# A change to a kernel

A Trainium2 kernel in Tile for eight cores. Each change is traced through the code before it is run; then its result is given, and at the end why.

## The inputs

From the reference program:

~~~python
kernel_name = 'mk_decoder_postln_d1_seqx_r4_8a495b'
~~~

The reference program's inputs, by name, type and shape, before any split over the cores:

~~~text
x: bfloat16 [4, 512, 256]
ctx_1024: bfloat16 [4, 1601, 256]
L0_attn_in_proj_w: bfloat16 [768, 256]
L0_attn_in_proj_b: bfloat16 [768]
L0_attn_out_proj_w: bfloat16 [256, 512]
L0_attn_out_proj_b: bfloat16 [256]
L0_attn_dyn_w: bfloat16 [240, 256]
L0_attn_dyn_b: bfloat16 [240]
L0_xattn_w_q: bfloat16 [256, 1024]
L0_xattn_w_kv: bfloat16 [256, 2048]
L0_xattn_w_out: bfloat16 [1024, 256]
L0_xattn_b_out: bfloat16 [256]
L0_ffn_Wg: bfloat16 [256, 8]
L0_ffn_W1: bfloat16 [8, 256, 512]
L0_ffn_b1: bfloat16 [8, 512]
L0_ffn_W2: bfloat16 [8, 512, 256]
L0_ffn_b2: bfloat16 [8, 256]
~~~

## The kernel

This version passes the check below.

~~~python
import concourse.bass as bass
import concourse.tile as tile
from concourse import mybir
from concourse.masks import make_identity
from concourse.kernels.custom_comms.mesh import tile_mesh_allgather_device
F32 = mybir.dt.float32
BF = mybir.dt.bfloat16
AF = mybir.ActivationFunctionType
ALU = mybir.AluOpType
AX = mybir.AxisListType
PSUM = bass.MemoryType.PSUM
EPS = 1e-5
L_MIN = 1e-15
L_MAX = 1e15
NK = 1601
NKT = 13
GROUPS = [[0, 1], [2, 3]]
UNITS = [(0, 0), (0, 1), (1, 1), (1, 0)]
ORDER = [(q, o, g) for q in range(2) for o, g in ((0, 0), (1, 0), (1, 1), (0, 1))]
ALL = [list(range(8))]
def input_shard_spec():
    return {
        "x": (None, "hbm", None),
        "ctx_1024": (("core_a", "core_b"), None, None),
    }
def kernel(tc, ins, outs):
    nc = tc.nc
    with (
        tc.tile_pool(name="const", bufs=1) as cp,
        tc.tile_pool(name="work", bufs=2) as wp,
        tc.tile_pool(name="pt", bufs=5) as pp,
        tc.tile_pool(name="ht", bufs=4) as hp_,
        tc.tile_pool(name="psS", bufs=2, space=PSUM) as psS,
        tc.tile_pool(name="psO", bufs=1, space=PSUM) as psO,
        tc.tile_pool(name="psM", bufs=2, space=PSUM) as psM,
    ):
        with tc.manual_schedule(engines={mybir.EngineType.PE, mybir.EngineType.SP, mybir.EngineType.Pool}):
            body(tc, nc, ins, outs, cp, wp, pp, hp_, psS, psO, psM)
def body(tc, nc, ins, outs, cp, wp, pp, hp_, psS, psO, psM):
    out = outs[0]
    x = ins["x"]
    ctx = ins["ctx_1024"]
    act = nc.scalar.copy
    dve = nc.vector.tensor_copy
    ident = cp.tile([128, 128], BF, name="ident")
    make_identity(nc, ident[:])
    ones0 = cp.tile([128, 128], BF, name="ones0")
    nc.vector.memset(ones0[:], 0.0)
    nc.vector.memset(ones0[0:1, :], 1.0)
    wsrc = cp.tile([128, 512], BF, name="wsrc")
    nc.vector.memset(wsrc[:], 0.0)
    brow = cp.tile([128, 1584], BF, name="brow")
    nc.vector.memset(brow[:], 0.0)
    epst = cp.tile([128, 1], F32, name="epst")
    nc.vector.memset(epst[:], EPS)
    p_pool = nc.gpsimd.partition_id()
    xT = cp.tile([128, 2, 1024], BF, name="xT")
    xTo = cp.tile([128, 2, 256], BF, name="xTo")
    xo = cp.tile([128, 2, 256], BF, name="xo")
    wiT = cp.tile([128, 2, 768], BF, name="wiT")
    dyT = cp.tile([128, 2, 304], BF, name="dyT")
    woT = cp.tile([128, 4, 256], BF, name="woT")
    cT = cp.tile([128, 2, 1616], BF, name="cT")
    dysel = cp.tile([64, 256], BF, name="dysel")
    clast = cp.tile([1, 256], BF, name="clast")
    wo = cp.tile([128, 2, 512], BF, name="wo")
    wop = cp.tile([128, 2, 512], BF, name="wop")
    bvp = cp.tile([128, 2], BF, name="bvp")
    wkv = cp.tile([128, 2, 1024], BF, name="wkv")
    wq = cp.tile([128, 2, 512], BF, name="wq")
    wout = cp.tile([128, 8, 256], BF, name="wout")
    wg = cp.tile([128, 2, 8], BF, name="wg")
    w1 = cp.tile([128, 2, 8, 512], BF, name="w1")
    w2 = cp.tile([128, 4, 8, 256], BF, name="w2")
    b1n = cp.tile([32, 128], BF, name="b1n")
    b2 = cp.tile([128, 256], BF, name="b2")
    dw = ins["L0_attn_dyn_w"]
    db = ins["L0_attn_dyn_b"]
    bi = ins["L0_attn_in_proj_b"]
    p_act = nc.scalar.partition_id()
    t_act = p_act // 2
    h_act = p_act % 2
    wkvv = ins["L0_xattn_w_kv"][:, :].rearrange("(k p) (a h c) -> p k a h c", p=128, a=2, h=2)
    for k in range(2):
        nc.scalar.dma_start(wkv[:, k, 0:512], wkvv[:, k, 0, bass.ds(h_act, 1), :])
    nc.scalar.dma_start(xo[:], x[bass.ds(t_act, 1), :, :].rearrange("o (q p) c -> p (o q) c", p=128))
    nc.sync.dma_start_transpose(cT[:, :, 0:1600], ctx[0, 0:1600, :])
    nc.sync.dma_start_transpose(wiT[:], ins["L0_attn_in_proj_w"][:, :])
    nc.sync.dma_start_transpose(xT[:], x[:, :, :].flatten_outer_dims())
    nc.scalar.dma_start(dysel[:], dw[:, :].rearrange("(h k) c -> h k c", k=15)[:, bass.ds(7 - t_act, 4), :])
    nc.scalar.dma_start(brow[0:1, 0:768], bi[:].unsqueeze(0))
    nc.scalar.dma_start(brow[0:1, 768:1008], db[:].unsqueeze(0))
    nc.scalar.dma_start(
        brow[0:1, 1008:1072].rearrange("p (h k) -> p h k", k=4),
        db[:].rearrange("(h k) -> h k", k=15)[:, bass.ds(7 - t_act, 4)].unsqueeze(0),
    )
    nc.sync.dma_start_transpose(dyT[:, :, 0:240], dw[:, :])
    nc.scalar.dma_start(bvp[:], bi[512:768].rearrange("(c p) -> p c", p=128))
    for k in range(2):
        nc.scalar.dma_start(wkv[:, k, 512:1024], wkvv[:, k, 1, bass.ds(h_act, 1), :])
    nc.scalar.dma_start(wo[:], ins["L0_attn_out_proj_w"][:, :].rearrange("(a p) c -> p a c", p=128))
    nc.scalar.preload_act_table_set("natural_log_exp_and_others")
    nc.sync.dma_start(clast[:], ctx[0, 1600:1601, :])
    nc.sync.dma_start(brow[0:1, 1072:1328], ins["L0_attn_out_proj_b"][:].unsqueeze(0))
    nc.sync.dma_start(brow[0:1, 1328:1584], ins["L0_xattn_b_out"][:].unsqueeze(0))
    h_sp = nc.sync.partition_id() % 2
    wqv = ins["L0_xattn_w_q"][:, :].rearrange("(k p) (h c) -> p k h c", p=128, h=2)
    for k in range(2):
        nc.sync.dma_start(wq[:, k, :], wqv[:, k, bass.ds(h_sp, 1), :])
    woutv = ins["L0_xattn_w_out"][:, :].rearrange("(g k p) c -> p g k c", p=128, g=2)
    nc.sync.dma_start(wout[:, 0:4, :], woutv[:, bass.ds(h_sp, 1), :, :].rearrange("p g k c -> p (g k) c"))
    nc.sync.dma_start(wout[:, 4:8, :], woutv[:, bass.ds(1 - h_sp, 1), :, :].rearrange("p g k c -> p (g k) c"))
    for a in range(2):
        for g in range(2):
            nc.gpsimd.tensor_copy(
                wop[:, a, g * 256 : (g + 1) * 256].rearrange("p (d h) -> p d h", h=16),
                wo[:, a, g * 256 : (g + 1) * 256].rearrange("p (h d) -> p d h", d=16),
            )
    iota8 = cp.tile([128, 8], F32, name="iota8")
    nc.gpsimd.iota(iota8[:], pattern=[[1, 8]], base=0, channel_multiplier=0, allow_small_or_imprecise_dtypes=True)
    vaug = cp.tile([128, NKT, 8, 65], BF, name="vaug")
    nc.gpsimd.memset(vaug[:, 12], 0.0)
    nc.gpsimd.memset(vaug[:, :, :, 64:65], 1.0)
    PR = []
    for i in range(2):
        t = cp.tile([128, 512], BF, name=f"PR{i}")
        nc.gpsimd.memset(t[:], 0.0)
        PR.append(t)
    nc.gpsimd.memset(b2[:], 0.0)
    def ffn_loads():
        nc.sync.dma_start(wg[:], ins["L0_ffn_Wg"][:, :].rearrange("(k p) c -> p k c", p=128))
        nc.sync.dma_start(b1n[:], ins["L0_ffn_b1"][:, :].rearrange("e (k p) -> (e k) p", p=128))
        nc.sync.dma_start(b2[0:8, :], ins["L0_ffn_b2"][:, :])
        for e in range(0, 8, 2):
            for i in range(2):
                nc.sync.dma_start(w1[:, :, e + i, :], ins["L0_ffn_W1"][e + i].rearrange("(k p) h -> p k h", p=128))
            for i in range(2):
                nc.sync.dma_start(w2[:, :, e + i, :], ins["L0_ffn_W2"][e + i].rearrange("(k p) d -> p k d", p=128))
    ffn_loads()
    def transpose(o, i):
        nc.tensor.transpose(o, i, ident[0 : i.shape[0], 0 : i.shape[0]])
    def mtile():
        return psM.tile([128, 512], F32, name="m")
    def mtileb():
        return psM.tile([128, 1024], BF, name="m")
    mm = nc.tensor.matmul
    def warm(n, w=512):
        ps = mtile()
        for i in range(n):
            mm(ps[:, 0:w], ones0[:], wsrc[:, 0:w], start=True, stop=True)
    vTo = cp.tile([128, 2, 256], BF, name="vTo")
    bvf = cp.tile([128, 2], F32, name="bvf")
    lg = [cp.tile([128, 19, 16], F32, name=f"lg{q}") for q in range(2)]
    qd = [cp.tile([128, 16, 16], BF, name=f"qd{q}") for q in range(2)]
    kvd = [cp.tile([128, 4, 2, 16, 16], BF, name=f"kvd{q}") for q in range(2)]
    W = [cp.tile([128, 2, 4, 16], BF, name=f"W{q}") for q in range(2)]
    prods = {}
    x1 = [cp.tile([128, 256], F32, name=f"x1_{q}") for q in range(2)]
    x1T = {(q, o): cp.tile([128, 256], BF, name=f"x1T{q}{o}") for q in range(2) for o in range(2)}
    QT = {u: cp.tile([128, 4, 128], BF, name=f"QT{u[0]}{u[1]}") for u in UNITS}
    KT = cp.tile([128, 4, NK], BF, name="KT")
    On = {u: cp.tile([128, 2, 260], BF, name=f"On{u[0]}{u[1]}") for u in UNITS}
    OT = [cp.tile([128, 8, 128], BF, name=f"OT{q}") for q in range(2)]
    rx = [cp.tile([128, 8, 256], BF, name=f"rx{q}") for q in range(2)]
    rO = [[cp.tile([128, 8, 260], BF, name=f"rO{q}{g}") for g in range(2)] for q in range(2)]
    rY = rx
    Op = [cp.tile([128, 2, 260], BF, name=f"Op{q}") for q in range(2)]
    def exchange(dst, src):
        tile_mesh_allgather_device(tc, dst[:], src, "R p f -> S p R f", replica_groups=ALL)
    def partner(r):
        return r[:].rearrange("p (a b) f -> p a b f", b=2)[:, bass.ds(p_pool // 2, 1), bass.ds(1 - p_pool % 2, 1), :]
    def x1_ex(q):
        exchange(rx[q], x1T[q, 0][:])
        nc.gpsimd.tensor_copy(x1T[q, 1][:].rearrange("p (a b f) -> p a b f", a=1, b=1), partner(rx[q]))
    def O_ex(q, g):
        exchange(rO[q][g], On[q, 1][:, g, :])
        nc.gpsimd.tensor_copy(Op[q][:, g, :].rearrange("p (a b f) -> p a b f", a=1, b=1), partner(rO[q][g]))
    def prep1():
        pst = mtileb()
        for k in range(2):
            for pt in range(2):
                transpose(pst[:, (k * 2 + pt) * 128 : (k * 2 + pt + 1) * 128], xo[:, pt, k * 128 : (k + 1) * 128])
        dve(xTo[:], pst[:, 0:512].rearrange("p (k c) -> p k c", k=2))
    def prep2():
        pst = mtileb()
        for k in range(2):
            transpose(pst[:, k * 64 : (k + 1) * 64], dysel[:, k * 128 : (k + 1) * 128])
        dve(dyT[:, :, 240:304], pst[:, 0:128].rearrange("p (k c) -> p k c", k=2))
        dve(bvf[:], bvp[:])
    def prep3():
        pst = mtileb()
        for c in range(4):
            for a in range(2):
                transpose(pst[:, c * 256 + a * 128 : c * 256 + (a + 1) * 128], wop[:, a, c * 128 : (c + 1) * 128])
        dve(woT[:], pst[:].rearrange("p (c e) -> p c e", c=4))
    def prep4():
        pst = mtileb()
        for k in range(2):
            transpose(pst[:, 2 * k : 2 * k + 1], clast[:, k * 128 : (k + 1) * 128])
        dve(cT[:, :, 1600:1601], pst[:, 0:4].rearrange("p (k c) -> p k c", k=2)[:, :, 0:1])
    def vproj_own():
        ps = mtile()
        for c in range(2):
            for k in range(2):
                mm(ps[:, c * 256 : (c + 1) * 256], wiT[:, k, 512 + c * 128 : 640 + c * 128], xTo[:, k, :], start=(c == 0 and k == 0), stop=(k == 1), skip_group_check=True)
        for c in range(2):
            nc.vector.tensor_scalar(vTo[:, c, :], ps[:, c * 256 : (c + 1) * 256], bvf[:, c : c + 1], None, op0=ALU.add)
    def a_q(q, eng):
        ps = mtile()
        for k in range(2):
            mm(ps[:, 0:256], xTo[:, k, q * 128 : (q + 1) * 128], wiT[:, k, 0:256], start=(k == 0), stop=False)
        mm(ps[:, 0:256], ones0[:], brow[:, 0:256], start=False, stop=True)
        eng(qd[q][:].rearrange("p d h -> p h d"), ps[:, 0:256].rearrange("p (h d) -> p h d", d=16))
    def a_kv(q, s, eng):
        ps = mtile()
        mm(ps[:, 256:512], ones0[:], brow[:, 512:768], start=True, stop=False, skip_group_check=True)
        for k in range(2):
            mm(ps[:], xT[:, k, s * 256 + q * 128 : s * 256 + (q + 1) * 128], wiT[:, k, 256:768], start=False, stop=(k == 1), skip_group_check=True)
        eng(kvd[q][:, s].rearrange("p a d h -> p a h d"), ps[:].rearrange("p (a h d) -> p a h d", a=2, d=16))
    def a_lg(q, eng):
        ps = mtile()
        for k in range(2):
            mm(ps[:, 0:304], vTo[:, k, q * 128 : (q + 1) * 128], dyT[:, k, :], start=(k == 0), stop=False)
        mm(ps[:, 0:304], ones0[:], brow[:, 768:1072], start=False, stop=True)
        eng(lg[q][:, 0:15, :].rearrange("p k h -> p h k"), ps[:, 0:240].rearrange("p (h k) -> p h k", k=15))
        eng(lg[q][:, 15:19, :].rearrange("p k h -> p h k"), ps[:, 240:304].rearrange("p (h k) -> p h k", k=4))
    def a_conv_softmax(q):
        l = lg[q]
        mx = wp.tile([128, 16], F32, name="mx")
        nc.vector.tensor_reduce(mx[:], l[:, 0:15, :].rearrange("p k h -> p h k"), axis=AX.X, op=ALU.max)
        nc.vector.tensor_sub(l[:], l[:], mx[:].unsqueeze(1).to_broadcast([128, 19, 16]))
        nc.scalar.activation(l[:], l[:], AF.Exp)
        zc = wp.tile([128, 16], F32, name="zc")
        nc.vector.tensor_reduce(zc[:], l[:, 0:15, :].rearrange("p k h -> p h k"), axis=AX.X, op=ALU.add)
        nc.vector.reciprocal(zc[:], zc[:])
        nc.vector.tensor_mul(W[q][:, 1], l[:, 15:19, :], zc[:].unsqueeze(1).to_broadcast([128, 4, 16]))
    def a_attn(q):
        prod = wp.tile([128, 4, 256], BF, name="prod")
        sc = wp.tile([128, 4, 16], F32, name="sc")
        nc.vector.tensor_mul(
            prod[:],
            kvd[q][:, :, 0].rearrange("p s d h -> p s (d h)"),
            qd[q][:].rearrange("p d h -> p (d h)").unsqueeze(1).to_broadcast([128, 4, 256]),
        )
        nc.vector.tensor_reduce(sc[:], prod[:].rearrange("p s (d h) -> p s h d", h=16), axis=AX.X, op=ALU.add)
        ma = wp.tile([128, 16], F32, name="ma")
        nc.vector.tensor_reduce(ma[:], sc[:].rearrange("p s h -> p h s"), axis=AX.X, op=ALU.max)
        nc.vector.tensor_sub(sc[:], sc[:], ma[:].unsqueeze(1).to_broadcast([128, 4, 16]))
        nc.scalar.activation(sc[:], sc[:], AF.Exp, scale=0.25)
        za = wp.tile([128, 16], F32, name="za")
        nc.vector.tensor_reduce(za[:], sc[:].rearrange("p s h -> p h s"), axis=AX.X, op=ALU.add)
        nc.vector.reciprocal(za[:], za[:])
        nc.vector.tensor_mul(W[q][:, 0], sc[:], za[:].unsqueeze(1).to_broadcast([128, 4, 16]))
    def a_prod(q, g):
        prod = wp.tile([128, 4, 16, 16], BF, name=f"prod2_{g}")
        nc.vector.tensor_mul(prod[:], kvd[q][:, :, 1], W[q][:, g].unsqueeze(2).to_broadcast([128, 4, 16, 16]))
        prods[q, g] = prod
    catT = [cp.tile([128, 4, 128], BF, name=f"catT{q}") for q in range(2)]
    def a_sum(q, g, eng):
        ps = mtile()
        prod = prods[q, g]
        for c in range(2):
            for s in range(4):
                mm(
                    ps[:, c * 128 : (c + 1) * 128],
                    prod[:, s, c * 8 : (c + 1) * 8, :].rearrange("p d h -> p (d h)"),
                    ident[:],
                    start=(c == 0 and s == 0), stop=(s == 3), skip_group_check=True,
                )
        eng(catT[q][:, g * 2 : g * 2 + 2, :], ps[:, 0:256].rearrange("p (c t) -> p c t", c=2))
    def layernorm(y, outs_):
        st = wp.tile([128, 6], F32, name="st")
        mv = wp.tile([128, 2], F32, name="mv")
        rs = wp.tile([128, 1], F32, name="rs")
        nc.vector.bn_stats(st[:], y)
        nc.vector.bn_aggr(mv[:], st[:])
        nc.scalar.activation(rs[:], mv[:, 1:2], AF.Ln, bias=epst[:])
        nc.scalar.activation(rs[:], rs[:], AF.Exp, scale=-0.5)
        for o in outs_:
            nc.vector.tensor_scalar(o, y, mv[:, 0:1], rs[:], op0=ALU.subtract, op1=ALU.mult)
    def a_out(q):
        ps = mtile()
        for c in range(4):
            mm(ps[:, 0:256], catT[q][:, c, :], woT[:, c, :], start=(c == 0), stop=False)
        mm(ps[:, 0:256], ones0[:], brow[:, 1072:1328], start=False, stop=True)
        y = wp.tile([128, 256], F32, name="y1")
        xb = wp.tile([128, 256], BF, name="x1b")
        nc.vector.tensor_add(y[:], ps[:, 0:256], xo[:, q])
        layernorm(y[:], [xb[:], x1[q][:]])
        return xb
    def to_T(dst, src):
        pst = mtileb()
        for k in range(2):
            transpose(pst[:, k * 128 : (k + 1) * 128], src[:, k * 128 : (k + 1) * 128])
        dve(dst, pst[:, 0:256])
    def qproj(u):
        ps = mtile()
        for i in range(4):
            for k in range(2):
                mm(ps[:, i * 128 : (i + 1) * 128], wq[:, k, i * 128 : (i + 1) * 128], x1T[u][:, k * 128 : (k + 1) * 128], start=(i == 0 and k == 0), stop=(k == 1), skip_group_check=True)
        dve(QT[u][:], ps[:].rearrange("p (h t) -> p h t", h=4))
    def kproj(hp, b, eng):
        ps = psS.tile([128, 2, 512], F32, name="s")
        n = 0
        for j in range(2):
            c0 = b * 1024 + j * 512
            m = min(512, NK - c0)
            n += m
            for k in range(2):
                mm(ps[:, j, 0:m], wkv[:, k, hp * 128 : (hp + 1) * 128], cT[:, k, c0 : c0 + m], start=(k == 0), stop=(k == 1))
        eng(KT[:, hp, b * 1024 : b * 1024 + n], ps[:].rearrange("p j c -> p (j c)")[:, 0:n])
    def kproj1(hp, c0):
        n = min(512, NK - c0)
        ps = mtile()
        for k in range(2):
            mm(ps[:, 0:n], wkv[:, k, hp * 128 : (hp + 1) * 128], cT[:, k, c0 : c0 + n], start=(k == 0), stop=(k == 1))
        dve(KT[:, hp, c0 : c0 + n], ps[:, 0:n])
    def vproj(b, eng):
        ps = psS.tile([128, 2, 512], F32, name="s")
        kts = [kt for kt in (2 * b, 2 * b + 1) if kt < NKT]
        n = min(128, NK - kts[0] * 128)
        for j, kt in enumerate(kts):
            for k in range(2):
                mm(ps[0:n, j, :], cT[:, k, kt * 128 : kt * 128 + n], wkv[:, k, 512:1024], start=(k == 0), stop=(k == 1))
        m = len(kts)
        eng(vaug[0:n, kts[0] : kts[0] + m, :, 0:64], ps[0:n, 0:m, :].rearrange("p j (h d) -> p j h d", d=64))
    chunks = []
    for q, o, gi in ORDER:
        u = (q, o)
        grp = GROUPS[gi]
        for hi, hp in enumerate(grp):
            for b in range(3):
                chunks.append((u, gi, [(hp, hi, kt) for kt in range(4 * b, 4 * b + 4)], hi == 0 and b == 0, False))
        chunks.append((u, gi, [(hp, hi, 12) for hi, hp in enumerate(grp)], False, True))
    ptile = {}
    oacc = {}
    def S(g):
        u, gi, items, first, rem = chunks[g]
        n = 65 if rem else 128
        ps = psS.tile([128, 2, 512], F32, name="s")
        for i, (hp, hi, kt) in enumerate(items):
            for j in range(2):
                mm(ps[0:n, j, i * 128 : (i + 1) * 128], KT[64 * j : 64 * j + 64, hp, kt * 128 : kt * 128 + n], QT[u][64 * j : 64 * j + 64, hp, :], start=True, stop=True)
        w = 128 * len(items)
        P = PR[len(oacc) % 2][:].rearrange("p (j w) -> p j w", j=2) if rem else pp.tile([128, 2, 512], BF, name="P")
        nc.scalar.activation(P[0:n, :, 0:w], ps[0:n, :, 0:w], AF.Exp, scale=0.125)
        ptile[g] = P
    def AV(g):
        u, gi, items, first, rem = chunks[g]
        if first:
            oacc[u, gi] = [psO.tile([128, 4, 65], F32, name=f"o{r}") for r in range(2)]
        ot = oacc[u, gi]
        P = ptile[g]
        for i, (hp, hi, kt) in enumerate(items):
            for j in range(2):
                for r in range(2):
                    mm(
                        ot[r][:, hi * 2 + j, :],
                        P[64 * r : 64 * r + 64, j, i * 128 : (i + 1) * 128],
                        vaug[64 * r : 64 * r + 64, kt, hp * 2 + j, :],
                        start=(first and i == 0 and j == 0), stop=rem, skip_group_check=True,
                    )
        if rem:
            osb = wp.tile([128, 4, 65], F32, name="osb")
            rl = wp.tile([128, 4, 1], F32, name="rl")
            dve(osb[:], ot[0][:])
            nc.vector.tensor_add(osb[:], ot[1][:], osb[:])
            nc.vector.reciprocal(rl[:], osb[:, :, 64:65])
            nc.vector.tensor_mul(
                On[u][:, gi, 0:256].rearrange("p (h d) -> p h d", d=64),
                osb[:, :, 0:64],
                rl[:].to_broadcast([128, 4, 64]),
            )
            dve(On[u][:, gi, 256:260], osb[:, :, 64])
    def oT(q, own, g):
        src = On[q, 0] if own else Op[q]
        pst = mtileb()
        for i in range(2):
            transpose(pst[:, i * 128 : (i + 1) * 128], src[:, g, i * 128 : (i + 1) * 128])
        o = (0 if own else 4) + 2 * g
        dve(OT[q][:, o : o + 2, :], pst[:, 0:256].rearrange("p (h t) -> p h t", t=128))
    b1T = cp.tile([128, 32], F32, name="b1T")
    x2T = [cp.tile([128, 256], BF, name=f"x2T{q}") for q in range(2)]
    x2 = [cp.tile([128, 256], F32, name=f"x2_{q}") for q in range(2)]
    score = [cp.tile([128, 8], F32, name=f"score{q}") for q in range(2)]
    scb = [cp.tile([128, 128], BF, name=f"scb{q}") for q in range(2)]
    acc = [cp.tile([128, 256], F32, name=f"acc{q}") for q in range(2)]
    yo = [cp.tile([128, 256], BF, name=f"yo{q}") for q in range(2)]
    for q in range(2):
        nc.gpsimd.memset(scb[q][:], 0.0)
    hTs = {}
    x2bs = {}
    def f_b1():
        pst = mtileb()
        transpose(pst[:, 0:32], b1n[:])
        dve(b1T[:], pst[:, 0:32])
    y2p = [cp.tile([128, 256], F32, name=f"y2p{q}") for q in range(2)]
    def f_out_a(q, slots):
        ps = mtile()
        for i, hp in enumerate(slots):
            mm(ps[:, 0:256], OT[q][:, hp, :], wout[:, hp, :], start=(i == 0), stop=False)
        mm(ps[:, 0:256], ones0[:], brow[:, 1328:1584], start=False, stop=True)
        nc.vector.tensor_add(y2p[q][:], ps[:, 0:256], x1[q][:])
    def f_out_b(q, slots):
        ps = mtile()
        for i, hp in enumerate(slots):
            mm(ps[:, 0:256], OT[q][:, hp, :], wout[:, hp, :], start=(i == 0), stop=(i == len(slots) - 1))
        y = wp.tile([128, 256], F32, name="y2")
        xb = wp.tile([128, 256], BF, name="x2b")
        nc.vector.tensor_add(y[:], ps[:, 0:256], y2p[q][:])
        layernorm(y[:], [xb[:], x2[q][:]])
        x2bs[q] = xb
    def f_gate(q):
        ps = mtile()
        for k in range(2):
            mm(ps[:, 0:8], x2T[q][:, k * 128 : (k + 1) * 128], wg[:, k, :], start=(k == 0), stop=(k == 1))
        gl = wp.tile([128, 8], F32, name="gl")
        dve(gl[:], ps[:, 0:8])
        m8 = wp.tile([128, 8], F32, name="m8")
        ix = wp.tile([128, 8], mybir.dt.uint32, name="ix")
        nc.vector.max(m8[:], gl[:])
        nc.vector.max_index(ix[:], m8[:], gl[:])
        ixf = wp.tile([128, 2], F32, name="ixf")
        dve(ixf[:], ix[:, 0:2])
        dd = wp.tile([128, 2], F32, name="dd")
        nc.vector.tensor_sub(dd[:, 1:2], m8[:, 1:2], m8[:, 0:1])
        nc.scalar.activation(dd[:, 1:2], dd[:, 1:2], AF.Exp)
        nc.vector.tensor_scalar(dd[:, 0:1], dd[:, 1:2], 1.0, None, op0=ALU.add)
        nc.vector.reciprocal(dd[:, 0:1], dd[:, 0:1])
        nc.vector.tensor_mul(dd[:, 1:2], dd[:, 1:2], dd[:, 0:1])
        s1 = wp.tile([128, 2, 8], F32, name="s1")
        for i in range(2):
            nc.vector.tensor_scalar(s1[:, i], iota8[:], ixf[:, i : i + 1], dd[:, i : i + 1], op0=ALU.is_equal, op1=ALU.mult)
        nc.vector.tensor_add(score[q][:], s1[:, 0], s1[:, 1])
        dve(scb[q][:, 0:8], score[q][:])
    def f_b2(q):
        pst = mtileb()
        transpose(pst[:, 0:128], scb[q][:])
        scT = wp.tile([128, 128], BF, name="scT")
        dve(scT[:], pst[:, 0:128])
        ps = mtile()
        mm(ps[:, 0:256], scT[:], b2[:], start=True, stop=True)
        nc.vector.tensor_add(acc[q][:], ps[:, 0:256], acc[q][:])
    def f_h(q, e, alloc, eng):
        ps = alloc()
        for m in range(4):
            for k in range(2):
                mm(ps[:, m * 128 : (m + 1) * 128], w1[:, k, e, m * 128 : (m + 1) * 128], x2T[q][:, k * 128 : (k + 1) * 128], start=(m == 0 and k == 0), stop=(k == 1), skip_group_check=True)
        hT = hp_.tile([128, 4, 128], BF, name="hT")
        for m in range(4):
            b = b1T[:, e * 4 + m : e * 4 + m + 1]
            if eng == "act":
                nc.scalar.activation(hT[:, m, :], ps[:, m * 128 : (m + 1) * 128], AF.Relu, bias=b)
            else:
                nc.vector.tensor_scalar(hT[:, m, :], ps[:, m * 128 : (m + 1) * 128], b, 0.0, op0=ALU.add, op1=ALU.max)
        hTs[q, e] = hT
    def f_y(q, e, alloc):
        ps = alloc()
        hT = hTs[q, e]
        for m in range(4):
            mm(ps[:, 0:256], hT[:, m, :], w2[:, m, e, :], start=(m == 0), stop=(m == 3))
        nc.vector.scalar_tensor_tensor(acc[q][:], ps[:, 0:256], score[q][:, e : e + 1], (x2 if e == 0 else acc)[q][:], op0=ALU.mult, op1=ALU.add)
    def f_fin(q):
        layernorm(acc[q][:], [yo[q][:]])
    ov = out[:, :, :].rearrange("t (h q p) c -> p (t h) q c", h=2, p=128)
    def finish(q):
        f_fin(q)
        exchange(rY[q], yo[q][:])
        nc.sync.dma_start(ov[:, 0:4, q, :], rY[q][:, 0:4, :])
        nc.sync.dma_start(ov[:, 4:8, q, :], rY[q][:, 4:8, :])
    okt = cp.tile([128, 2, 2, 8], BF, name="okt")
    rF = cp.tile([128, 8, 32], BF, name="rF")
    ones = cp.tile([128, 1], BF, name="ones")
    nc.gpsimd.memset(ones[:], 1.0)
    flag = cp.tile([1, 1], mybir.dt.int32, name="flag")
    def g_check(q):
        for o, t in ((0, On[q, 0]), (1, Op[q])):
            lo = wp.tile([128, 2, 4], BF, name="lo")
            hi = wp.tile([128, 2, 4], BF, name="hi")
            nc.gpsimd.tensor_scalar(lo[:], t[:, :, 256:260], L_MIN, None, op0=ALU.is_gt)
            nc.gpsimd.tensor_scalar(hi[:], t[:, :, 256:260], L_MAX, None, op0=ALU.is_lt)
            nc.gpsimd.tensor_mul(okt[:, q, o, :].rearrange("p (g h) -> p g h", g=2), lo[:], hi[:])
    def g_exchange():
        exchange(rF, okt[:].rearrange("p q o h -> p (q o h)"))
    def g_flag():
        ps = mtile()
        mm(ps[0:1, 0:256], ones[:], rF[:].rearrange("p r f -> p (r f)"), start=True, stop=True)
        tot = wp.tile([1, 1], F32, name="tot")
        nc.vector.tensor_reduce(tot[:], ps[0:1, 0:256], axis=AX.X, op=ALU.add)
        nc.vector.tensor_scalar(flag[:], tot[:], 128.0 * 256.0, None, op0=ALU.is_lt)
    def redo():
        Pf = kvd[0][:].rearrange("p s a d h -> p (s a d h)")
        PT = kvd[1][:].rearrange("p s a d h -> p (s a d h)")
        h = nc.sync.partition_id() % 2
        for s in range(2):
            if s == 1:
                for k in range(2):
                    nc.sync.dma_start(wq[:, k, :], wqv[:, k, bass.ds(1 - h, 1), :])
                    for a in range(2):
                        nc.sync.dma_start(wkv[:, k, a * 512 : (a + 1) * 512], wkvv[:, k, a, bass.ds(1 - h, 1), :])
                for hp in range(4):
                    for b in range(2):
                        kproj(hp, b, act)
                for b in range(7):
                    vproj(b, act)
                for q in range(2):
                    qproj((q, 0))
            for q in range(2):
                for hp in range(4):
                    for j in range(2):
                        pss = []
                        mx = wp.tile([128, 2], F32, name="rmx")
                        for b in range(2):
                            ps = psS.tile([128, 2, 512], F32, name="s")
                            n = 0
                            for i in range(2):
                                c0 = b * 1024 + i * 512
                                m = min(512, NK - c0)
                                n += m
                                mm(ps[:, i, 0:m], QT[q, 0][64 * j : 64 * j + 64, hp, :], KT[64 * j : 64 * j + 64, hp, c0 : c0 + m], start=True, stop=True)
                            f = ps[:].rearrange("p i c -> p (i c)")[:, 0:n]
                            nc.vector.tensor_reduce(mx[:, b : b + 1], f, axis=AX.X, op=ALU.max)
                            pss.append((f, n))
                        nm = wp.tile([128, 1], F32, name="rnm")
                        nc.vector.tensor_reduce(nm[:], mx[:], axis=AX.X, op=ALU.max)
                        nc.vector.tensor_scalar(nm[:], nm[:], -0.125, None, op0=ALU.mult)
                        for b, (f, n) in enumerate(pss):
                            nc.scalar.activation(Pf[:, b * 1024 : b * 1024 + n], f, AF.Exp, bias=nm[:], scale=0.125)
                        for b in range(0, NKT, 4):
                            pst = mtileb()
                            nb = min(4, NKT - b)
                            for i in range(nb):
                                n = min(128, NK - (b + i) * 128)
                                nc.tensor.transpose(pst[0:n, i * 128 : (i + 1) * 128], Pf[:, (b + i) * 128 : (b + i) * 128 + n], ident[:])
                            n = min(128, NK - b * 128)
                            dve(PT[0:n, b * 128 : (b + nb) * 128], pst[0:n, 0 : nb * 128])
                        po = psO.tile([128, 65], F32, name="o0")
                        for kt in range(NKT):
                            n = min(128, NK - kt * 128)
                            mm(po[:], PT[0:n, kt * 128 : (kt + 1) * 128], vaug[0:n, kt, hp * 2 + j, :], start=(kt == 0), stop=(kt == NKT - 1))
                        rl = wp.tile([128, 1], F32, name="rrl")
                        nc.vector.reciprocal(rl[:], po[:, 64:65])
                        g, c = divmod(hp * 128 + j * 64, 256)
                        nc.vector.tensor_scalar(On[q, 0][:, g, c : c + 64], po[:, 0:64], rl[:], None, op0=ALU.mult)
                for g in range(2):
                    pst = mtileb()
                    for i in range(2):
                        transpose(pst[:, i * 128 : (i + 1) * 128], On[q, 0][:, g, i * 128 : (i + 1) * 128])
                    o = s * 4 + g * 2
                    dve(OT[q][:, o : o + 2, :], pst[:, 0:256].rearrange("p (h t) -> p h t", t=128))
        for q in range(2):
            f_out_a(q, (0, 1, 2, 3))
            f_out_b(q, (4, 5, 6, 7))
            to_T(x2T[q][:], x2bs[q])
            f_gate(q)
            for e in range(8):
                f_h(q, e, mtile, "act")
                f_y(q, e, mtile)
            f_b2(q)
            finish(q)
    warm(14)
    kproj(0, 0, act)
    prep1()
    prep2()
    kproj(1, 0, act)
    vproj_own()
    kproj(2, 0, act)
    a_lg(0, act)
    a_q(0, act)
    for s in range(4):
        a_kv(0, s, act)
    a_conv_softmax(0)
    a_attn(0)
    a_prod(0, 0)
    a_prod(0, 1)
    prep4()
    kproj(0, 1, act)
    vproj(0, act)
    kproj(1, 1, act)
    vproj(1, act)
    prep3()
    vproj(2, act)
    vproj(3, act)
    a_sum(0, 0, act)
    a_sum(0, 1, act)
    vproj(4, act)
    a_out_xb = a_out(0)
    vproj(5, act)
    kproj(2, 1, act)
    vproj(6, act)
    to_T(x1T[0, 0][:], a_out_xb)
    x1_ex(0)
    kproj(3, 0, act)
    qproj((0, 0))
    fill = {}
    def at(g, fn, *a):
        fill.setdefault(g, []).append((fn, a))
    state = {}
    cs = list(range(0, NK, 512))
    at(0, a_lg, 1, dve)
    at(0, a_q, 1, dve)
    at(1, a_conv_softmax, 1)
    at(2, a_kv, 1, 0, dve)
    at(4, qproj, (0, 1))
    at(6, a_kv, 1, 1, dve)
    at(6, a_kv, 1, 2, dve)
    at(8, a_kv, 1, 3, dve)
    at(8, kproj1, 3, cs[2])
    at(9, a_attn, 1)
    at(9, a_prod, 1, 1)
    at(9, a_prod, 1, 0)
    at(10, kproj1, 3, cs[3])
    at(10, oT, 0, True, 0)
    at(14, a_sum, 1, 1, dve)
    at(14, a_sum, 1, 0, dve)
    at(18, lambda: state.__setitem__("xb", a_out(1)))
    at(18, f_b1)
    at(19, O_ex, 0, 0)
    at(22, lambda: to_T(x1T[1, 0][:], state["xb"]))
    at(22, O_ex, 0, 1)
    at(22, x1_ex, 1)
    at(24, qproj, (1, 0))
    at(26, oT, 0, False, 0)
    at(30, qproj, (1, 1))
    at(30, oT, 0, False, 1)
    at(32, oT, 0, True, 1)
    at(34, f_out_a, 0, (0, 1, 4, 5, 6, 7))
    at(34, f_out_b, 0, (2, 3))
    at(38, lambda: to_T(x2T[0][:], x2bs[0]))
    at(40, f_gate, 0)
    for e in range(8):
        at(40 + 2 * e, f_h, 0, e, mtile, "dve")
        if e < 6:
            at(44 + 2 * e, f_y, 0, e, mtile)
    at(42, oT, 1, True, 0)
    at(44, O_ex, 1, 0)
    at(49, oT, 1, False, 0)
    at(50, O_ex, 1, 1)
    at(50, g_check, 0)
    NCH = len(chunks)
    S(0)
    S(1)
    for g in range(NCH):
        if g + 2 < NCH:
            S(g + 2)
        for fn, a in fill.pop(g, []):
            fn(*a)
        if g >= 1:
            AV(g - 1)
    AV(NCH - 1)
    assert not fill
    f_y(0, 6, mtile)
    f_y(0, 7, mtile)
    oT(1, False, 1)
    f_out_a(1, (4, 5, 6, 7, 0, 1))
    oT(1, True, 1)
    f_out_b(1, (2, 3))
    f_b2(0)
    g_check(1)
    g_exchange()
    warm(8)
    to_T(x2T[1][:], x2bs[1])
    def halloc(e):
        if e % 2 == 0:
            return lambda: psS.tile([128, 512], F32, name="s")
        return mtile
    def yalloc(e):
        return lambda: psO.tile([128, 256], F32, name=f"o{e % 2}")
    AHEAD = 4
    engs = ["act", "act", "dve", "act", "act", "dve", "act", "act"]
    f_h(1, 0, halloc(0), engs[0])
    f_gate(1)
    for e in range(1, AHEAD):
        f_h(1, e, halloc(e), engs[e])
    finish(0)
    for e in range(8):
        f_y(1, e, yalloc(e))
        if e + AHEAD < 8:
            f_h(1, e + AHEAD, halloc(e + AHEAD), engs[e + AHEAD])
        if e == 2:
            f_b2(1)
        if e == 6:
            g_flag()
    finish(1)
    fl = nc.values_load(flag[:], min_val=0, max_val=1)
    with tc.If(fl != 0, preferred_fallthrough_block=False):
        redo()
~~~

## The check

Each version is built for the chip and then run in the instruction-level simulator with its race detector on. The run must end, and the outputs must be finite and agree with the reference within bounds. A version can fail by a data race, a semaphore race, a deadlock, NaN or inf, wrong values, a read of memory that it has not written, or a refusal by the build. The simulator fills memory that was never written with NaN and refuses most reads of bytes that still belong to an earlier tile. Tile gives a tile its slot at its first write; tiles of one tag take their slots in the order in which the code first writes them, while other ready work may be reordered; a deadlock over slots is found when the kernel is built.

## Change 1, to the kernel above

~~~diff
--- before.py
+++ after.py
@@ -80,26 +80,27 @@
     p_act = nc.scalar.partition_id()
     t_act = p_act // 2
     h_act = p_act % 2
+    t_pool = p_pool // 2
     wkvv = ins["L0_xattn_w_kv"][:, :].rearrange("(k p) (a h c) -> p k a h c", p=128, a=2, h=2)
+    nc.sync.dma_start_transpose(cT[:, :, 0:1600], ctx[0, 0:1600, :])
+    nc.sync.dma_start_transpose(wiT[:], ins["L0_attn_in_proj_w"][:, :])
+    nc.sync.dma_start_transpose(xT[:], x[:, :, :].flatten_outer_dims())
+    nc.sync.dma_start_transpose(dyT[:, :, 0:240], dw[:, :])
     for k in range(2):
         nc.scalar.dma_start(wkv[:, k, 0:512], wkvv[:, k, 0, bass.ds(h_act, 1), :])
     nc.scalar.dma_start(xo[:], x[bass.ds(t_act, 1), :, :].rearrange("o (q p) c -> p (o q) c", p=128))
-    nc.sync.dma_start_transpose(cT[:, :, 0:1600], ctx[0, 0:1600, :])
-    nc.sync.dma_start_transpose(wiT[:], ins["L0_attn_in_proj_w"][:, :])
-    nc.sync.dma_start_transpose(xT[:], x[:, :, :].flatten_outer_dims())
     nc.scalar.dma_start(dysel[:], dw[:, :].rearrange("(h k) c -> h k c", k=15)[:, bass.ds(7 - t_act, 4), :])
-    nc.scalar.dma_start(brow[0:1, 0:768], bi[:].unsqueeze(0))
-    nc.scalar.dma_start(brow[0:1, 768:1008], db[:].unsqueeze(0))
-    nc.scalar.dma_start(
+    nc.scalar.preload_act_table_set("natural_log_exp_and_others")
+    nc.gpsimd.dma_start(bvp[:], bi[512:768].rearrange("(c p) -> p c", p=128))
+    nc.gpsimd.dma_start(brow[0:1, 0:768], bi[:].unsqueeze(0))
+    nc.gpsimd.dma_start(brow[0:1, 768:1008], db[:].unsqueeze(0))
+    nc.gpsimd.dma_start(
         brow[0:1, 1008:1072].rearrange("p (h k) -> p h k", k=4),
-        db[:].rearrange("(h k) -> h k", k=15)[:, bass.ds(7 - t_act, 4)].unsqueeze(0),
+        db[:].rearrange("(h k) -> h k", k=15)[:, bass.ds(7 - t_pool, 4)].unsqueeze(0),
     )
-    nc.sync.dma_start_transpose(dyT[:, :, 0:240], dw[:, :])
-    nc.scalar.dma_start(bvp[:], bi[512:768].rearrange("(c p) -> p c", p=128))
     for k in range(2):
-        nc.scalar.dma_start(wkv[:, k, 512:1024], wkvv[:, k, 1, bass.ds(h_act, 1), :])
-    nc.scalar.dma_start(wo[:], ins["L0_attn_out_proj_w"][:, :].rearrange("(a p) c -> p a c", p=128))
-    nc.scalar.preload_act_table_set("natural_log_exp_and_others")
+        nc.gpsimd.dma_start(wkv[:, k, 512:1024], wkvv[:, k, 1, bass.ds(p_pool % 2, 1), :])
+    nc.gpsimd.dma_start(wo[:], ins["L0_attn_out_proj_w"][:, :].rearrange("(a p) c -> p a c", p=128))
     nc.sync.dma_start(clast[:], ctx[0, 1600:1601, :])
     nc.sync.dma_start(brow[0:1, 1072:1328], ins["L0_attn_out_proj_b"][:].unsqueeze(0))
     nc.sync.dma_start(brow[0:1, 1328:1584], ins["L0_xattn_b_out"][:].unsqueeze(0))
@@ -186,7 +187,6 @@
         for k in range(2):
             transpose(pst[:, k * 64 : (k + 1) * 64], dysel[:, k * 128 : (k + 1) * 128])
         dve(dyT[:, :, 240:304], pst[:, 0:128].rearrange("p (k c) -> p k c", k=2))
-        dve(bvf[:], bvp[:])
     def prep3():
         pst = mtileb()
         for c in range(4):
@@ -199,6 +199,7 @@
             transpose(pst[:, 2 * k : 2 * k + 1], clast[:, k * 128 : (k + 1) * 128])
         dve(cT[:, :, 1600:1601], pst[:, 0:4].rearrange("p (k c) -> p k c", k=2)[:, :, 0:1])
     def vproj_own():
+        dve(bvf[:], bvp[:])
         ps = mtile()
         for c in range(2):
             for k in range(2):
@@ -234,15 +235,13 @@
         nc.vector.tensor_reduce(zc[:], l[:, 0:15, :].rearrange("p k h -> p h k"), axis=AX.X, op=ALU.add)
         nc.vector.reciprocal(zc[:], zc[:])
         nc.vector.tensor_mul(W[q][:, 1], l[:, 15:19, :], zc[:].unsqueeze(1).to_broadcast([128, 4, 16]))
+    sct = [cp.tile([128, 4, 16], F32, name=f"sct{q}") for q in range(2)]
+    def a_score(q, s):
+        prod = wp.tile([128, 256], BF, name="prod")
+        nc.vector.tensor_mul(prod[:], kvd[q][:, s, 0].rearrange("p d h -> p (d h)"), qd[q][:].rearrange("p d h -> p (d h)"))
+        nc.vector.tensor_reduce(sct[q][:, s], prod[:].rearrange("p (d h) -> p h d", h=16), axis=AX.X, op=ALU.add)
     def a_attn(q):
-        prod = wp.tile([128, 4, 256], BF, name="prod")
-        sc = wp.tile([128, 4, 16], F32, name="sc")
-        nc.vector.tensor_mul(
-            prod[:],
-            kvd[q][:, :, 0].rearrange("p s d h -> p s (d h)"),
-            qd[q][:].rearrange("p d h -> p (d h)").unsqueeze(1).to_broadcast([128, 4, 256]),
-        )
-        nc.vector.tensor_reduce(sc[:], prod[:].rearrange("p s (d h) -> p s h d", h=16), axis=AX.X, op=ALU.add)
+        sc = sct[q]
         ma = wp.tile([128, 16], F32, name="ma")
         nc.vector.tensor_reduce(ma[:], sc[:].rearrange("p s h -> p h s"), axis=AX.X, op=ALU.max)
         nc.vector.tensor_sub(sc[:], sc[:], ma[:].unsqueeze(1).to_broadcast([128, 4, 16]))
@@ -561,29 +560,30 @@
     warm(14)
     kproj(0, 0, act)
     prep1()
+    kproj(1, 0, act)
+    a_q(0, act)
+    vproj_own()
+    kproj(2, 0, dve)
     prep2()
-    kproj(1, 0, act)
-    vproj_own()
-    kproj(2, 0, act)
-    a_lg(0, act)
-    a_q(0, act)
     for s in range(4):
         a_kv(0, s, act)
-    a_conv_softmax(0)
+        a_score(0, s)
+    a_lg(0, act)
     a_attn(0)
     a_prod(0, 0)
+    a_conv_softmax(0)
     a_prod(0, 1)
     prep4()
     kproj(0, 1, act)
     vproj(0, act)
     kproj(1, 1, act)
     vproj(1, act)
+    vproj(2, act)
     prep3()
-    vproj(2, act)
     vproj(3, act)
     a_sum(0, 0, act)
     a_sum(0, 1, act)
-    vproj(4, act)
+    vproj(4, dve)
     a_out_xb = a_out(0)
     vproj(5, act)
     kproj(2, 1, act)
@@ -606,6 +606,8 @@
     at(6, a_kv, 1, 2, dve)
     at(8, a_kv, 1, 3, dve)
     at(8, kproj1, 3, cs[2])
+    for s in range(4):
+        at((2, 6, 6, 8)[s], a_score, 1, s)
     at(9, a_attn, 1)
     at(9, a_prod, 1, 1)
     at(9, a_prod, 1, 0)
~~~

### Trace

1. The diff, in order.
 - H1, loads: adds `t_pool = p_pool // 2`. The four SP transposes (`cT`, `wiT`, `xT`, `dyT`) become consecutive. `preload_act_table_set` moves up. `bvp`, `brow[0:1, 0:1072]`, the V half of `wkv`, and `wo` move from the ACT queue to Pool.
 - H2/H3: `dve(bvf[:], bvp[:])` moves from `prep2` to `vproj_own`.
 - H4: new const tiles `sct0`, `sct1` ([128,4,16] F32) and `a_score`. Tag `prod` shrinks to [128,256]; tag `sc` goes.
 - H5: prologue order changes, and `kproj(2, 0)` and `vproj(4)` drain on DVE (psS tag `s`, psM tag `m`).
 - H6: `a_score(1, s)` is placed at chunks 2, 6, 6, 8.

2. H1, indices. `p_pool` is `nc.gpsimd.partition_id()`, taken before these lines, so a Pool-issued DMA uses a Pool value. For core 0, `7 - t_pool` is 7, slice 7..10; for core 7 it is 4, slice 4..7. Both are inside k=15 and equal the ACT-side `7 - t_act` that still serves `dysel`. `p_pool % 2` equals `h_act`, so the K half (ACT) and V half (Pool) of `wkv` take the same head half. Shapes: `brow[0:1, 1008:1072]` is 1x16x4 = 64 elements, and the source is 16x4. Indices agree.

3. H1, legality. The Trainium skill's page on DMA says SWDGE issued from GpSimd does plain copies, while the plain DMA transpose is HWDGE only. The moved ones are plain; all transposes stay on `nc.sync`. Would SWDGE have to cast? It could, but these inputs went through HWDGE into the same BF tiles, and HWDGE cannot cast, so no cast arises. `bvp` has 256 two-byte runs, slow but few. All destinations are SBUF.

4. H1, transposes in flight. Does a second transposing stream appear? Only SP transposes, and Pool's copies do not. The page's silent-corruption case needs two transposing streams, so it is not met here.

5. H1, who writes first. `brow` is zeroed by `nc.vector.memset(brow[:], 0.0)` before any row load; the Pool DMAs overwrite row 0 later in the code, a tracked write-after-write. The SP pieces cover 1072:1584, disjoint from 0:1072. `wo` is read by Pool `tensor_copy` into `wop`, traced after the `wo` DMA. Pool is in manual order: identity, the moved loads, then the `wop` copies. Could Pool block for ever there? Its loads wait on a DVE memset with no input; the copies wait on a DMA already issued ahead of them. No line before them needs Pool's later work, so no cycle.

6. H2/H3. `bvf` is read in `vproj_own` as `bvf[:, c : c + 1]`. Its writer is now the first line of the same function, and `bvp` comes from the Pool DMA. `prep2` no longer writes it, and no other reader precedes `vproj_own`. The F32 scalar for `tensor_scalar` is unchanged.

7. H4, the arithmetic. For s=0, `kvd[q][:, 0, 0]` is [128,16,16], merged to 256, times `qd` merged to 256. The reduction view `p h d` sums d, giving 16 values in `sct[q][:, 0]`. Trips s=1, 2, 3 fill the other rows, so all 64 values exist before `a_attn` reads. The output is F32. Both operands are BF in SBUF starting at partition 0, so the two-input quadrant rule does not arise. The result matches the old broadcast product with the same sum.
 `a_attn` then overwrites `sct[q]` by subtraction and Exp in place. Is `sct[q]` used twice? q=0 and q=1 have separate tiles, and `redo` never calls `a_attn`. Closed.
 Tag `prod` has 2 slots; its third tile waits for the first `tensor_reduce`, a DVE instruction already traced before it. The first two tiles' reads need nothing later, so slots free. Per partition `prod` drops from 2x2048 to 2x512 bytes, `sc` loses 512 and `sct` adds 512: space falls.

8. H5, readers against writers. `a_q(0)` needs `xTo` from `prep1`, which is earlier. `a_kv(0, s)` needs `xT`, `wiT` and `brow`. `a_score(0, s)` follows both `a_q(0)` and its `a_kv`. `a_lg(0)` reads `dyT[:, :, 240:304]`, written by `prep2`, and `vTo`; both are traced earlier. `a_attn(0)` fills `W[0][:, 0]` before `a_prod(0, 0)`; `a_conv_softmax(0)` fills `W[0][:, 1]` before `a_prod(0, 1)`. Their temporaries `mx`, `zc`, `ma`, `za` have separate tags. `prep3` feeds `woT`, still ahead of `a_out(0)`.

9. H5, slots on in-order PE. psM tiles: warm, prep1, a_q, vproj_own, prep2, a_kv x4, a_lg. The third (`a_q`) takes the warm slot, whose only accesses are PE writes. `vproj_own` waits for prep1's DVE copy; `prep2` waits for the ACT drain of `a_q`. The first `a_kv` waits for `vproj_own`'s two DVE adds, which need `bvp`. Each wait names a drain whose inputs come from earlier PE work or loads.
 psS: kproj(0,0), kproj(1,0), kproj(2,0). The third waits for the first ACT drain, and the next, `kproj(0, 1)`, for the second. `vproj(2)` before `prep3` uses psS while `prep3` uses psM, so no crossing occurs. Could the DVE drain of `kproj(2, 0)` sit behind something that needs a later PE tile? DVE work traced ahead of it needs no later PE tile; the slot order follows the code. No cycle.

10. H5, DVE evacuation. The Trainium skill's page on PSUM lets VectorE read PSUM; output goes to BF SBUF. For `kproj(2, 0)`, n is 1024 over two banks, and both were written. `vproj(4)` has kts 8 and 9 with n=128. `vaug` has Pool's memsets traced ahead. The readers in `S` and `AV` are untouched.

11. H6. Calls append in order. Chunk 2: `a_kv(1,0)` then score 0. Chunk 6: `a_kv(1,1)`, `a_kv(1,2)`, scores 1 and 2. Chunk 8: `a_kv(1,3)`, `kproj1`, score 3. Chunk 9: `a_attn(1)`. `qd[1]` is written at chunk 0. All four rows of `sct[1]` exist in time; `a_score` takes no PSUM.

12. Weighing. The riskiest new accesses are the Pool-queue loads with Pool offsets. `p_pool` taken on gpsimd and the preceding `brow` memset close them. How the unseen `tile_mesh_allgather_device` shares Pool's queue with these plain loads is not printed, and the verdict does not rest on it. No fault was found; a pass is forecast.

Verdict before the run: it passes the check (chance of passing: 89 in 100).

### Result

The version passed the check.

## Why change 1 passed

A near version read memory that it had not written, or went out of bounds:

~~~text
concourse.bass_interp.WorkerFailure: Worker process crashed during simulation: 1 (exit code 1), 2 (exit code 1), 3 (exit code 1), 4 (exit code 1), 5 (exit code 1), 6 (exit code 1), 7 (exit code 1), 8 (exit code 1)
Worker 1 raised RuntimeError: Attempt to read data for sbuf tensor bvf_214 (id: 36) accessed memory that's uninitialized
(The other workers' errors are in this exception's `raised`, and on stderr.)
~~~

From that version to this one:

~~~diff
--- before.py
+++ after.py
@@ -188,5 +188,4 @@
             transpose(pst[:, k * 64 : (k + 1) * 64], dysel[:, k * 128 : (k + 1) * 128])
         dve(dyT[:, :, 240:304], pst[:, 0:128].rearrange("p (k c) -> p k c", k=2))
-        dve(bvf[:], bvp[:])
     def prep3():
         pst = mtileb()
@@ -201,4 +200,5 @@
         dve(cT[:, :, 1600:1601], pst[:, 0:4].rearrange("p (k c) -> p k c", k=2)[:, :, 0:1])
     def vproj_own():
+        dve(bvf[:], bvp[:])
         ps = mtile()
         for c in range(2):
~~~

The place most easily broken is the first read of `bvf`. In `vproj_own` each `nc.vector.tensor_scalar(vTo[:, c, :], ..., bvf[:, c : c + 1], ...)` takes it as a per-partition scalar, and the new prologue calls `vproj_own()` before `prep2()`, where the passing kernel called `prep2()` first. The old writer, `dve(bvf[:], bvp[:])`, stood in `prep2`. The change makes it the first line of `vproj_own`, so the write is traced before both reads whatever the prologue order.

The near version differs only in that line's place: the copy is still in `prep2`. There `vproj_own` is traced with no earlier write of `bvf`, and Tile can only order a read behind a write already traced. Its run stopped with "Attempt to read data for sbuf tensor bvf_214 (id: 36) accessed memory that's uninitialized". The deciding rule comes from the code order and that message: a tile read as an operand of a vector instruction, as `bvf` is here, needs an earlier traced write of the bytes read.

The other moves hold too: `t_pool` and `p_pool % 2` reproduce the ACT-side indices, `brow` is zeroed before its row loads, `prep2` still precedes `a_lg(0, act)`, and each `sct` row is written before `a_attn` reads it.

On a chip. No chip run of this version is shown, and a pass in the simulator leaves that open.

The trace in hindsight. The forecast was right. Step 6 decided it: the copy is now the first line of `vproj_own`, and no other reader comes earlier. Step 9's slot count holds: the two psM slots alternate, so `a_q` takes the warm slot, `vproj_own` waits for prep1's DVE copy and `prep2` for the ACT drain of `a_q`. Step 1 is false in "`vproj(4)` drain on DVE (psS tag `s`, psM tag `m`)": both `kproj` and `vproj` allocate from psS tag `s`, none from psM. Step 12 named the Pool loads as riskiest; the near run points to `bvf` instead. The pass settles the doubt over Pool's queue for the simulator alone.

To carry over. When a prologue's calls are reordered, list for each moved function every tile it reads and check that the writer, possibly inside another helper, is still called first.
